# Operand of the filler matmuls that keep the tensor engine busy during the first score-maxima group

A Trainium2 kernel in raw Bass, reviewed for correctness before it was run.

## The reference

~~~python
import numpy as np
import jax
import jax.numpy as jnp
def _softmax(x, axis=-1):
    return jax.nn.softmax(x, axis=axis)
def _gelu(x):
    return jax.nn.gelu(x, approximate=True)
def _silu(x):
    return jax.nn.silu(x)
def _sigmoid(x):
    return jax.nn.sigmoid(x)
def _layernorm(x, axis=-1, eps=1e-05):
    m = jnp.mean(x, axis=axis, keepdims=True)
    v = jnp.var(x, axis=axis, keepdims=True)
    return (x - m) / jnp.sqrt(v + eps)
def _scatter_add(tgt, idx, src, axis=0):
    return tgt.at[idx].add(src)
def _segment_sum(src, seg, n):
    return jax.ops.segment_sum(src, seg, n)
kernel_name = 'mk_decoder_postln_d1_seqx_r8_f3f241'
def setup_inputs(seed: int=0):
    np.random.seed(seed)
    _w = jnp.asarray
    def _rec_inputs():
        import jax
        import jax.numpy as jnp
        _rk = jax.random.key(seed)
        x = 0.0001212 + 1 * jax.random.normal(jax.random.fold_in(_rk, 1), (4, 256, 256), jnp.float32)
        _lenS = 256 - jax.random.randint(jax.random.fold_in(_rk, 7), (4,), 0, max(1, 256 // 4) + 1, jnp.int32)
        _lenS2 = 256 - jax.random.randint(jax.random.fold_in(_rk, 8), (4,), 0, max(1, 256 // 4) + 1, jnp.int32)
        _ctx_2048P = jax.random.normal(jax.random.fold_in(_rk, 11), (4, 16, 256), jnp.float32)
        _ctx_2048c = jax.random.dirichlet(jax.random.fold_in(_rk, 511), 0.3 * jnp.ones((16,), jnp.float32), (4, 256))
        _ctx_2048t = jnp.einsum('bsk,bkd->bsd', _ctx_2048c, _ctx_2048P)
        _ctx_2048t = _ctx_2048t * jax.lax.rsqrt(jnp.mean(jnp.square(_ctx_2048t)) + 1e-12) * 0.953939
        ctx_2048 = 0.000173663 + 1.0001 * (_ctx_2048t + 0.3 * jax.random.normal(jax.random.fold_in(_rk, 611), (4, 256, 256), jnp.float32))
        return (x, ctx_2048)
    x, ctx_2048 = _rec_inputs()
    def _L0_attn_setup():
        import jax, jax.numpy as jnp
        import numpy as np
        D_MODEL = 256
        N_HEADS = 32
        N_KV_HEADS = 8
        D_K = D_MODEL // N_HEADS
        REPS = N_HEADS // N_KV_HEADS
        B, S = (2, 256)
        key = jax.random.key(seed)
        ks = jax.random.split(key, 6)
        sd = 1.0 / np.sqrt(D_MODEL)
        return {'x': jax.random.normal(ks[0], (B, S, D_MODEL), jnp.float32), 'Wq': jax.random.normal(ks[1], (D_MODEL, N_HEADS * D_K), jnp.float32) * sd, 'bq': jnp.zeros((N_HEADS * D_K,), jnp.float32), 'Wk': jax.random.normal(ks[2], (D_MODEL, N_KV_HEADS * D_K), jnp.float32) * sd, 'bk': jnp.zeros((N_KV_HEADS * D_K,), jnp.float32), 'Wv': jax.random.normal(ks[3], (D_MODEL, N_KV_HEADS * D_K), jnp.float32) * sd, 'bv': jnp.zeros((N_KV_HEADS * D_K,), jnp.float32), 'Wo': jax.random.normal(ks[4], (N_HEADS * D_K, D_MODEL), jnp.float32) * sd, 'bo': jnp.zeros((D_MODEL,), jnp.float32)}
    _L0_attn_all = _L0_attn_setup()
    _L0_attn_in = {k: v for k, v in _L0_attn_all.items() if k in ('Wq', 'bq', 'Wk', 'bk', 'Wv', 'bv', 'Wo', 'bo')}
    del _L0_attn_all
    def _L0_xattn_setup():
        import jax, jax.numpy as jnp
        import numpy as np
        B_DIM, T_DIM, C_DIM = (16, 128, 256)
        def _wkv(w, u, k, v):
            Bn, Tn, Cn = k.shape
            NEG_INF = jnp.float32(-1e+38)
            def step(carry, kv_t):
                p, q, o = carry
                kt, vt = kv_t
                no = jnp.maximum(o, u + kt)
                A = jnp.exp(o - no)
                E = jnp.exp(u + kt - no)
                y = (A * p + E * vt) / (A * q + E)
                no2 = jnp.maximum(w + o, kt)
                A2 = jnp.exp(w + o - no2)
                E2 = jnp.exp(kt - no2)
                return ((A2 * p + E2 * vt, A2 * q + E2, no2), y)
            init = (jnp.zeros((Bn, Cn), k.dtype), jnp.zeros((Bn, Cn), k.dtype), jnp.full((Bn, Cn), NEG_INF, k.dtype))
            kT = jnp.moveaxis(k, 1, 0)
            vT = jnp.moveaxis(v, 1, 0)
            _, yT = jax.lax.scan(step, init, (kT, vT))
            return jnp.moveaxis(yT, 0, 1)
        key = jax.random.key(seed)
        k1, k2, k3, k4 = jax.random.split(key, 4)
        w = -jnp.exp(jax.random.normal(k1, (C_DIM,), jnp.float32))
        u = jax.random.normal(k2, (C_DIM,), jnp.float32)
        k = jax.random.normal(k3, (B_DIM, T_DIM, C_DIM), jnp.float32)
        v = jax.random.normal(k4, (B_DIM, T_DIM, C_DIM), jnp.float32)
        return {'B': B_DIM, 'T': T_DIM, 'C': C_DIM, 'w': w, 'u': u, 'k': k, 'v': v}
    _L0_xattn_all = _L0_xattn_setup()
    _L0_xattn_in = {k: v for k, v in _L0_xattn_all.items() if k in ('w', 'u')}
    del _L0_xattn_all
    def _L0_ffn_setup():
        import jax, jax.numpy as jnp
        import numpy as np
        HID = 256
        INTER = 1024
        NEXP = 8
        TOPK = 2
        EPS = 1e-05
        def _mock_fused_moe(x, selected_experts, routing_weights, expert_weight):
            y = jnp.einsum('bsh,hd->bsd', x, expert_weight)
            scale = routing_weights.sum(axis=-1, keepdims=True)
            return y * scale
        key = jax.random.key(seed)
        ks = jax.random.split(key, 6)
        s = lambda fan_in: 1.0 / np.sqrt(fan_in)
        return {'hidden_states': jax.random.normal(ks[0], (4, 512, HID), dtype=jnp.float32), 'gate_w': jax.random.uniform(ks[1], (HID, NEXP), jnp.float32, -s(HID), s(HID)), 'up_w': jax.random.uniform(ks[2], (HID, INTER), jnp.float32, -s(HID), s(HID)), 'down_w': jax.random.uniform(ks[3], (INTER, HID), jnp.float32, -s(INTER), s(INTER)), 'expert_weight': jax.random.normal(ks[4], (HID, HID), dtype=jnp.float32), 'ln_gamma': jnp.ones((HID,), jnp.float32), 'ln_beta': jnp.zeros((HID,), jnp.float32)}
    _L0_ffn_all = _L0_ffn_setup()
    _L0_ffn_in = {k: v for k, v in _L0_ffn_all.items() if k in ('gate_w', 'up_w', 'down_w', 'expert_weight', 'ln_gamma', 'ln_beta')}
    del _L0_ffn_all
    return {'x': x, 'ctx_2048': ctx_2048, 'L0_attn_Wq': _L0_attn_in['Wq'], 'L0_attn_bq': _L0_attn_in['bq'], 'L0_attn_Wk': _L0_attn_in['Wk'], 'L0_attn_bk': _L0_attn_in['bk'], 'L0_attn_Wv': _L0_attn_in['Wv'], 'L0_attn_bv': _L0_attn_in['bv'], 'L0_attn_Wo': _L0_attn_in['Wo'], 'L0_attn_bo': _L0_attn_in['bo'], 'L0_xattn_w': _L0_xattn_in['w'], 'L0_xattn_u': _L0_xattn_in['u'], 'L0_ffn_gate_w': _L0_ffn_in['gate_w'], 'L0_ffn_up_w': _L0_ffn_in['up_w'], 'L0_ffn_down_w': _L0_ffn_in['down_w'], 'L0_ffn_expert_weight': _L0_ffn_in['expert_weight'], 'L0_ffn_ln_gamma': _L0_ffn_in['ln_gamma'], 'L0_ffn_ln_beta': _L0_ffn_in['ln_beta']}
def reference(x, ctx_2048, L0_attn_Wq, L0_attn_bq, L0_attn_Wk, L0_attn_bk, L0_attn_Wv, L0_attn_bv, L0_attn_Wo, L0_attn_bo, L0_xattn_w, L0_xattn_u, L0_ffn_gate_w, L0_ffn_up_w, L0_ffn_down_w, L0_ffn_expert_weight, L0_ffn_ln_gamma, L0_ffn_ln_beta):
    import jax
    import jax.numpy as jnp
    def _L0_attn_ref(x, Wq, bq, Wk, bk, Wv, bv, Wo, bo):
        import jax, jax.numpy as jnp
        import numpy as np
        D_MODEL = 256
        N_HEADS = 32
        N_KV_HEADS = 8
        D_K = D_MODEL // N_HEADS
        REPS = N_HEADS // N_KV_HEADS
        B, S = (2, 256)
        b, s, _ = x.shape
        Q = (x @ Wq + bq).reshape(b, s, N_HEADS, D_K).transpose(0, 2, 1, 3)
        K = (x @ Wk + bk).reshape(b, s, N_KV_HEADS, D_K).transpose(0, 2, 1, 3)
        V = (x @ Wv + bv).reshape(b, s, N_KV_HEADS, D_K).transpose(0, 2, 1, 3)
        K = jnp.repeat(K, REPS, axis=1)
        V = jnp.repeat(V, REPS, axis=1)
        scores = jnp.einsum('bhqd,bhkd->bhqk', Q, K) / jnp.sqrt(jnp.float32(D_K))
        attn = jax.nn.softmax(scores, axis=-1)
        out = jnp.einsum('bhqk,bhkd->bhqd', attn, V)
        out = out.transpose(0, 2, 1, 3).reshape(b, s, N_HEADS * D_K)
        return out @ Wo + bo
    def _L0_xattn_ref(B, T, C, w, u, k, v):
        import jax, jax.numpy as jnp
        import numpy as np
        B_DIM, T_DIM, C_DIM = (16, 128, 256)
        def _wkv(w, u, k, v):
            Bn, Tn, Cn = k.shape
            NEG_INF = jnp.float32(-1e+38)
            def step(carry, kv_t):
                p, q, o = carry
                kt, vt = kv_t
                no = jnp.maximum(o, u + kt)
                A = jnp.exp(o - no)
                E = jnp.exp(u + kt - no)
                y = (A * p + E * vt) / (A * q + E)
                no2 = jnp.maximum(w + o, kt)
                A2 = jnp.exp(w + o - no2)
                E2 = jnp.exp(kt - no2)
                return ((A2 * p + E2 * vt, A2 * q + E2, no2), y)
            init = (jnp.zeros((Bn, Cn), k.dtype), jnp.zeros((Bn, Cn), k.dtype), jnp.full((Bn, Cn), NEG_INF, k.dtype))
            kT = jnp.moveaxis(k, 1, 0)
            vT = jnp.moveaxis(v, 1, 0)
            _, yT = jax.lax.scan(step, init, (kT, vT))
            return jnp.moveaxis(yT, 0, 1)
        return _wkv(w, u, k, v)
    def _L0_ffn_ref(hidden_states, gate_w, up_w, down_w, expert_weight, ln_gamma, ln_beta):
        import jax, jax.numpy as jnp
        import numpy as np
        HID = 256
        INTER = 1024
        NEXP = 8
        TOPK = 2
        EPS = 1e-05
        def _mock_fused_moe(x, selected_experts, routing_weights, expert_weight):
            y = jnp.einsum('bsh,hd->bsd', x, expert_weight)
            scale = routing_weights.sum(axis=-1, keepdims=True)
            return y * scale
        residuals = hidden_states
        logits = jnp.einsum('bsh,he->bse', hidden_states, gate_w)
        routing_weights, selected_experts = jax.lax.top_k(logits, TOPK)
        h = jnp.einsum('bsh,hi->bsi', residuals, up_w)
        h = jnp.square(jax.nn.relu(h))
        shared_out = jnp.einsum('bsi,ih->bsh', h, down_w)
        moe_out = _mock_fused_moe(hidden_states, selected_experts, routing_weights, expert_weight)
        y = shared_out + moe_out
        mu = y.mean(axis=-1, keepdims=True)
        var = jnp.mean(jnp.square(y - mu), axis=-1, keepdims=True)
        return (y - mu) * jax.lax.rsqrt(var + EPS) * ln_gamma + ln_beta
    x = _layernorm(x + _L0_attn_ref(x, L0_attn_Wq, L0_attn_bq, L0_attn_Wk, L0_attn_bk, L0_attn_Wv, L0_attn_bv, L0_attn_Wo, L0_attn_bo), axis=-1)
    x = _layernorm(x + _L0_xattn_ref(4, 256, 256, L0_xattn_w, L0_xattn_u, x, ctx_2048), axis=-1)
    x = _layernorm(x + _L0_ffn_ref(x, L0_ffn_gate_w, L0_ffn_up_w, L0_ffn_down_w, L0_ffn_expert_weight, L0_ffn_ln_gamma, L0_ffn_ln_beta), axis=-1)
    return x
_drawn_inputs = setup_inputs
def setup_inputs(seed=0):
    import zlib
    import numpy as np
    out = dict(_drawn_inputs(seed))
    spreads = {'L0_attn_bq': (0.0, 0.679),
     'L0_attn_bk': (0.0, 0.8),
     'L0_attn_bv': (0.0, 0.1),
     'L0_attn_bo': (0.0, 0.1),
     'L0_ffn_ln_gamma': (1.0, 0.2),
     'L0_ffn_ln_beta': (0.0, 0.1)}
    factors = {}
    for name, (base, spread) in spreads.items():
        noise = np.random.default_rng([zlib.crc32(name.encode()), seed]).standard_normal(out[name].shape)
        drawn = base * np.exp(spread * noise) if base else spread * noise
        out[name] = jnp.asarray(drawn.astype(out[name].dtype))
    for name, factor in factors.items():
        out[name] = (out[name] * factor).astype(out[name].dtype)
    return out
~~~

## The kernel before

This version failed with a data race:

~~~text
RaceCondition: Single-core race (core 0)
WRITE(q_rows0) without proper synchronization with prior op READ(q_rows0) which is PE instruction #83, but this WRITE is only synchronized with PE instructions through #80. The current op is SDMA packets on HWDGE queue of SP (qSPDynamicHW) engines 0,1,2,3,4,5,6,7,8,9,10,11,12,13,14,15 (#11 on engine 0).
Prior Instruction I-394 :  PE Matmult wait:S[s_qrow0]>=2 out=[dt.float32@ps_exp0_set:[[512, 128], [1, 512]]] in=[dt.bfloat16@q_rows0_set:[[4096, 64], [256, 4], [1, 128]], dt.bfloat16@k_rows0_set:[[1024, 64], [1, 128]]] start_tensor_calc=True stop_tensor_calc=True tile_size=(64, 128) tile_position=(0, 0) 
Current Instruction I-70 :  SP DMACopy wait:S[s_a_read]>=3 out=[dt.bfloat16@q_rows0_set+24576:[[32768, 16], [256, 8], [1, 128]]] in=[dt.bfloat16@max_t_set:[[256, 128], [1, 1], [1, 128]]] queue=qSPDynamicHW mode=Copy oob_is_err=True cce_op=AluOpType.bypass single_packet=False ant_dge_precooked=False  update:S[s_mrows0_0]+=16
~~~

Parts that the change does not touch are left out, as marked.

~~~python
import concourse.bass as bass
from concourse import mybir
from contextlib import ExitStack
import numpy as np
def decoder_layer(nc, x, x_cols, ctx_cols, w_qk, w_post, up_w, down_w, out):
    fp32, bf16 = mybir.dt.float32, mybir.dt.bfloat16
    ALU = mybir.AluOpType
    ACT = mybir.ActivationFunctionType
    AX = mybir.AxisListType.X
    B, T, D = out.shape
    P = 128
    TT = T // P
    CT = D // P
    HD = 8
    KVD = 64
    NG = KVD // HD
    REP = D // KVD
    GS = 4
    NSET = NG // GS
    HS = GS * REP
    PARTS = 3
    HT = 2
    HALF = P // HT
    HH = HS // HT
    JH = GS // HT
    BLOCKS = [(0, 0), (0, 1), (1, 0), (0, 2), (1, 1), (2, 0)]
    SCALE = float(np.float32(1.0) / np.sqrt(np.float32(HD)))
    NI = 8
    NE = 8
    EPS = 1e-5
    NEG = -1e38
    ONE_PAIR = 1.0 + 2.0 ** -9 - 2.0 ** -16
    UNITS = 16
    PERIOD = TT * UNITS
    GROUPS = TT * B
    CHUNKS = [(b, (h,)) for b in range(B) for h in range(TT)]
    NC = len(CHUNKS)
    WIDE = sum(b < B - 1 for b, tiles in CHUNKS)
    PAIRING = 15
    AT = {
# ... lines 41 to 204 left out
    WARM = 8
    RAMP = range(3, 14)
    TICKS = range(max(max(v) for v in AT.values()) + 1)
    SQ_POOL = ()
    LOAD_AFTER = (0, 0, 0, 0, 0, 12, 24, 0, 0, 40, 0, 0, 0, 0)
    PARCELS = ((0,), (1,))
    NP = len(PARCELS)
    SCORE_MAX, SCORE_EXP, MAX_OF, EXP_OF = ({tick: n for n, tick in enumerate(AT[name])}
# ... lines 213 to 225 left out
    DOWN_PARTS = 4
    ectx = ExitStack()
    with ectx:
        def sb(name, shape, dt=fp32):
            return ectx.enter_context(nc.sbuf_tensor(name, shape, dt))
        def ps(name, shape, dt=fp32):
            return ectx.enter_context(nc.psum_tensor(name, shape, dt))
        def sem(name):
            return ectx.enter_context(nc.semaphore(name))
# ... lines 235 to 242 left out
        KV_COLS = CT * 2 * KVD + NSET + 1
# ... lines 244 to 249 left out
        VECS = CT * (2 * D + NE)
# ... lines 251 to 264 left out
        k_rest, v_t = [kv[0:KVD] for kv in kv_rest], [kv[KVD:2 * KVD] for kv in kv_rest]
        q_rows = [sb(f"q_rows{b}", [P, NSET, HH, T], bf16) for b in range(B)]
        k_rows = [sb(f"k_rows{b}", [P, NSET * JH, T], bf16) for b in range(B)]
        sel_q = flat(up_sb[:, :, :]).bitcast(bf16)[:, 0:PARTS * P * HD].rearrange("p (a x i r) -> p a x i r", a=PARTS, x=HH, r=HD)
        sel_k = flat(down_sb[:, :, :]).bitcast(bf16)[0:KVD, 0:PARTS * KVD * HD] \
# ... lines 270 to 276 left out
        max_t = sb("max_t", [P, NSET, P], bf16)
        probs = [sb(f"probs{i}", [P, REP * P]) for i in range(8)]
        heads_t = [sb(f"heads_t{i}", [P, REP * P]) for i in range(2)]
        inv_sum = sb("inv_sum", [P, NSET, REP * GS])
        att = sb("att", [P, TT, CT, P])
        att_t = sb("att_t", [P, CT, T])
# ... lines 283 to 314 left out
        ps_max = [ps(f"ps_max{i}", [P, 2, T]) for i in range(2)]
        ps_exp = [ps(f"ps_exp{i}", [P, REP * P]) for i in range(2)]
        ps_heads = [ps(f"ps_heads{i}", [P, REP * P]) for i in range(2)]
        ps_a = ps("ps_a", [P, 2 * T])
        ps_b = ps("ps_b", [P, 2 * T])
# ... lines 320 to 388 left out
        A_BY = in_order([(name, b) for name in ("k", "q0", "q1", "v") for b in range(B)
# ... lines 390 to 392 left out
        A_USE = {use: i for i, use in enumerate(A_BY)}
# ... lines 394 to 400 left out
            return k // 4, JH * tile + k // 2 % 2, k % 2
        def first_step(use):
            name, p = use
            return (f"up{2 * int(name[1])}" if name[0] == "u" else f"{name}_0" if name[0] == "d" else name), p
        ffn_banks = [ps_b[:, :], flat(ps_max[0][:, :, :]), flat(ps_max[1][:, :, :]), ps_exp[0][:, :], ps_exp[1][:, :],
                     ps_heads[0][:, :]]
        def ffn_bank(name, p):
            if p < WIDE:
                return 0
            if name.startswith("u"):
                return 3 + int(name[1:]) % 2
            return {"expert0": 1, "expert1": 2, "down0": 0, "down1": 5}[name]
        FFN_USES = [(name, p) for p in range(NC)
                    for name in [f"expert{i}" for i in CHUNKS[p][1]] + [f"u{u}" for u in range(up_count(p))]
                    + [f"down{i}" for i in CHUNKS[p][1]]]
        FFN_USE = {}
        for k in range(len(ffn_banks)):
            uses = sorted((use for use in FFN_USES if ffn_bank(*use) == k),
                          key=lambda use: AT[first_step(use)[0]][use[1]])
            FFN_USE.update({use: i for i, use in enumerate(uses)})
        def ffn_filled(engine, name, p):
            engine.wait_ge(s_ffn[ffn_bank(name, p)], FFN_USE[name, p] + 1)
        def ffn_read(engine, name, p):
            engine.wait_ge(s_ffn_read[ffn_bank(name, p)], FFN_USE[name, p] + 1)
        def down_part(p, i):
            k = ffn_bank(f"down{i}", p)
            return ffn_banks[k][:, i * D:i * D + D] if p < WIDE else ffn_banks[k][:, 0:D]
        def ups_before(p):
            return sum(up_count(q) for q in range(p))
        def downs_read(engine, p):
            for i in CHUNKS[p][1]:
                ffn_read(engine, f"down{i}", p)
        def stores(p, i):
            return sum(CHUNKS[q][1][0] == i for q in range(p))
        def stored(engine, p):
            i = CHUNKS[p][1][0]
            engine.wait_ge(s_store[i], 16 * stores(p + 1, i))
        def chunk_done(engine, sems, p):
            engine.wait_ge(sems[p >= WIDE], p + 1 - WIDE * (p >= WIDE))
        def routes_before(p, i):
            return sum(i in CHUNKS[q][1] for q in range(p))
        def units_up_to(s, sets):
            return UNITS * s + max(i for i in range(UNITS) if maxima_of(i)[0] in sets) + 1
        def of_sets(tile, sets):
            return tile[:, sets[0]:sets[-1] + 1]
        def row_block(rows, r):
            return rows[r::HD]
        def q_row_copies(engine, b, g, qp, among=range(PARTS)):
            for r, block in enumerate(BLOCKS):
                if block[0] == qp and block[1] in among:
                    engine.dma_start(row_block(q_rows[b][:, g], r), q_parts[b % 2][:, qp, g, :]) \
                        .then_inc(s_rows[b][g], 16)
        def k_row_copies(engine, b, kp):
            for r, block in enumerate(BLOCKS):
                if block[1] == kp:
                    engine.dma_start(row_block(k_rows[b][:, :, :], r), k_parts[b % 2][:, kp, :]) \
                        .then_inc(s_krows[b], 16)
        def rows_of_part(side, part):
            return [r for r, block in enumerate(BLOCKS) if block[side] == part]
        def runs(rows):
            return [rows[0:2], rows[2:]] if len(rows) > 2 else [rows]
        def picked(ap, rows):
            return ap[:, :, :, rows[0]:rows[-1] + 1:max(rows[-1] - rows[0], 1)]
        def selector(engine_copy, sel, side, n, heads, done):
            for part in range(PARTS):
                for rows in runs(rows_of_part(side, part)):
                    if rows:
                        src = ident[0:n, 0:n].rearrange("p (i x r) -> p x i r", x=heads, r=1)
                        engine_copy(picked(sel[:, part], rows),
                                    src.broadcast_to([n, heads, n // heads, len(rows)])).then_inc(done, 1)
        SEL_COPIES = sum(len([r for r in runs(rows_of_part(0, part)) if r]) for part in range(PARTS))
        k_banks = [ps_b, ps_exp[1]]
        q_banks = [ps_exp[0], ps_heads[0], ps_b, ps_exp[1]]
        def q_bank(b, g):
            return ps_heads[g][:, 0:T] if b == 0 else ps_a[:, 0:T]
        block = ectx.enter_context(nc.Block())
        @block.sync
        def _(sp):
            def load(j):
                tiles = ((x_t[1], x_cols[1], s_xt[1]), (x_t[2], x_cols[2], s_xt[2]), (x_t[3], x_cols[3], s_xt[3]),
                         (x_in[0], x[0], s_x[0]), (ctx_t[0], ctx_cols[0], s_ctx[0]),
                         (post_sb, w_post, s_w_post), (up_sb, up_w, s_up), (x_in[1], x[1], s_x[1]), (ctx_t[1], ctx_cols[1], s_ctx[1]),
                         (down_sb, down_w, s_down), (x_in[2], x[2], s_x[2]), (ctx_t[2], ctx_cols[2], s_ctx[2]),
                         (x_in[3], x[3], s_x[3]), (ctx_t[3], ctx_cols[3], s_ctx[3]))
                dst, src, done = tiles[j]
                if j == 3:
                    sp.wait_ge(s_rows[0][1], 16 * len(BLOCKS))
                if LOAD_AFTER[j]:
                    sp.wait_ge(s_max, LOAD_AFTER[j])
                sp.dma_start(dst[:] if len(dst.shape) == 2 else flat(dst[:, :, :]), src).then_inc(done, 16)
            sp.dma_start(flat(x_t[0][:, :, :]), x_cols[0]).then_inc(s_xt[0], 16)
            sp.dma_start(qk_sb[:, KV_COLS:], w_qk[:, KV_COLS:]).then_inc(s_wq, 16)
            for tick in TICKS:
                for b in range(B):
                    for kp, done in enumerate((s_k1, s_k2, s_k3)):
                        if b >= 1 and AT[f"kc{kp}"][b] == tick:
                            sp.wait_ge(s_ones, 2 * b)
                            sp.wait_ge(done, b + 1)
                            k_row_copies(sp, b, kp)
                    for g in range(NSET):
                        for qp, done in enumerate((s_q1, s_q2, s_q3)):
                            if (b >= 1 or g >= 1) and AT[f"qc{g}{qp}"][b] == tick:
                                if b == 0:
                                    sp.wait_ge(s_q0_zero, 1)
                                else:
                                    sp.wait_ge(s_ones, 2 * b)
                                sp.wait_ge(done[g], b + 1)
                                q_row_copies(sp, b, g, qp)
                for j in range(14):
                    if AT["load"][j] == tick:
                        load(j)
                for s in range(GROUPS):
                    b, h = s // TT, s % TT
                    for n, sets in enumerate(PARCELS):
                        if AT[f"mc{n}"][s] == tick:
                            a_done(sp, (f"m{n}", s))
                            for g in sets:
                                sp.dma_start(row_block(q_rows[b][:, g, :, h * P:h * P + P], len(BLOCKS)),
                                             max_t[:, g, :]).then_inc(s_mrows[s % 3][g], 16)
                for p, (b, tiles) in enumerate(CHUNKS):
                    if AT["store"][p] == tick:
                        chunk_done(sp, s_out, p)
                        if len(tiles) == TT:
                            sp.dma_start(out[b].rearrange("(t p) c -> p t c", p=P), y_out[:]).then_inc(s_store[tiles[0]], 16)
                        else:
                            i = tiles[0]
                            sp.dma_start(out[b, i * P:i * P + P, :], y_out[:, i, :]).then_inc(s_store[tiles[0]], 16)
            for i in range(TT):
                sp.wait_ge(s_store[i], 16 * stores(NC, i))
        @block.tensor
        def _(pe):
            def open_a(use):
                if A_USE[use] >= 1:
                    a_done(pe, A_BY[A_USE[use] - 1])
            def open_ffn(name, p):
                k, n = ffn_bank(name, p), FFN_USE[name, p]
                if n >= 1:
                    pe.wait_ge(s_ffn_read[k], n)
                elif k in (1, 2):
                    pe.wait_ge(s_max, UNITS * GROUPS)
                elif k in (3, 4):
                    pe.wait_ge(s_exp, UNITS * GROUPS)
                elif k == 5:
                    pe.wait_ge(s_att, GROUPS - 1)
            def transposes(src, p):
                n = width(p)
                for c in range(CT):
                    for k, i in enumerate(CHUNKS[p][1]):
                        last = nc.tensor.transpose(ps_a[:, c * n + k * P:c * n + k * P + P],
                                                   src[:, i, c * P:c * P + P], ident[:, :])
                last.then_inc(s_a, 1)
            def maxima_unit(s, i):
                n, b, h = UNITS * s + i, s // TT, s % TT
                g, j, half = maxima_of(i)
                at, jj = HALF * (j // JH), j % JH
                if b == 0:
                    if h == 0 and i % 8 == 0:
                        pe.wait_ge(s_krow0, g + 1)
                    if h == 0 and g == 0:
                        pe.wait_ge(s_qrow0, 2 * jj + half + 1)
                elif h == 0 and i == 0:
                    pe.wait_ge(s_krows[b], 16 * len(BLOCKS))
                if h == 0 and i % 8 == 0 and (b >= 1 or g >= 1):
                    pe.wait_ge(s_rows[b][g], 16 * len(BLOCKS))
                if n >= 2:
                    pe.wait_ge(s_max, n - 1)
                for r in range(2):
                    last = nc.tensor.matmul(ps_max[n % 2][:, r, :],
                                            q_rows[b][at:at + HALF, g, REP * jj + 2 * half + r, h * P:h * P + P],
                                            k_rows[b][at:at + HALF, JH * g + jj, :], start=True, stop=True)
                last.then_inc(s_max_mm, 1)
            def exp_unit(s, i):
                n, b, h = UNITS * s + i, s // TT, s % TT
                g, kt, j = i // 8, (i // 4) % 2, i % 4
                at, jj = HALF * (j // JH), j % JH
                if i % 8 == 0:
                    pe.wait_ge(s_mrows[s % 3][g], 16 * (s // 3 + 1))
                if n >= 2:
                    pe.wait_ge(s_exp, n - 1)
                nc.tensor.matmul(ps_exp[n % 2][:, :], k_rows[b][at:at + HALF, JH * g + jj, kt * P:kt * P + P],
                                 q_rows[b][at:at + HALF, g, REP * jj:REP * jj + REP, h * P:h * P + P],
                                 start=True, stop=True).then_inc(s_exp_mm, 1)
            def pv_group(s, i):
                n, b = 4 * s + i, s // TT
                g, kt = i // 2, i % 2
                if s % TT == 0 and i == 0:
                    a_done(pe, ("v", b))
                pe.wait_ge(s_exp, 4 * n + 4)
                if i == 0 and s < 2:
                    pe.wait_ge(s_qrest[s], 1)
                if i == 0 and s >= 2:
                    pe.wait_ge(s_att, s - 1)
                for j in range(GS):
                    at = (NSET * kt + g) * (GS * 32 + HS) + 32 * j - HS * g
                    last = nc.tensor.matmul(ps_heads[s % 2][32 * j:32 * j + 32, :], flat(v_cols[b][:, :, :])[:, at:at + 32],
                                            probs[(4 * n + j) % 8][:, :], start=(i == 0), stop=(i == 2 * NSET - 1))
                last.then_inc(s_pv, 1)
            def keep_busy():
                pe.wait_ge(s_krow0, 1)
                pe.wait_ge(s_qrow0, 2)
                nc.tensor.matmul(ps_exp[0][:, :], k_rows[0][0:HALF, 0, 0:P], q_rows[0][0:HALF, 0, 0:REP, 0:P],
                                 start=True, stop=True)
            def idle_matmul(src):
                nc.tensor.matmul(ps_exp[0][:, :], src[:, 0:P], src[:, 0:P].rearrange("p (a t) -> p a t", a=1)
                                 .broadcast_to([P, REP, P]), start=True, stop=True)
            pe.wait_ge(s_warm, 1)
            for i in range(WARM):
                idle_matmul(flat(max_t[:, :, :]))
            pe.wait_ge(s_ident, 2)
            for tick in TICKS:
                n = SCORE_EXP.get(tick)
                if n is not None:
                    exp_unit(n // UNITS, n % UNITS)
                n = SCORE_MAX.get(tick)
                if n is not None:
                    maxima_unit(n // UNITS, n % UNITS)
                    if n in RAMP:
                        keep_busy()
                for kp, done in enumerate((s_k1, s_k2, s_k3)):
                    if AT["ksel"][kp] == tick:
                        pe.wait_ge(done, 1)
                        if kp == 0:
                            pe.wait_ge(s_sel_k, SEL_COPIES)
                        for x in range(NSET * JH):
                            ins = nc.tensor.matmul(k_banks[x // 2][:, x % 2 * T:x % 2 * T + T],
                                                   sel_k[:, kp, x].rearrange("p i r -> p (i r)"), k_parts[0][:, kp, :],
                                                   start=(kp == 0 and x % 2 == 0),
                                                   stop=(kp == PARTS - 1 and x % 2 == 1))
                            if kp == PARTS - 1 and x % 2 == 1:
                                ins.then_inc(s_ksel, 1)
                for x, bank in enumerate(q_banks):
                    for qp, done in enumerate((s_q1, s_q2, s_q3)):
                        if AT[f"qsel{x}"][qp] == tick:
                            pe.wait_ge(done[0], 1)
                            if x == 0 and qp == 0:
                                pe.wait_ge(s_sel_q, SEL_COPIES)
                            if x == 1 and qp == 0:
                                pe.wait_ge(s_qrest[0], 1)
                            if x >= 2 and qp == 0:
                                pe.wait_ge(s_krow0, x - 1)
                            for y in range(2):
                                ins = nc.tensor.matmul(bank[:, y * T:y * T + T], sel_q[:, qp, 2 * x + y].rearrange("p i r -> p (i r)"),
                                                       q_parts[0][:, qp, 0, :],
                                                       start=(qp == 0 and y == 0), stop=(qp == PARTS - 1 and y == 1))
                            if qp == PARTS - 1:
                                ins.then_inc(s_qsel, 1)
                for b in range(B):
                    if AT["k"][b] == tick:
                        if b == 0:
                            pe.wait_ge(s_wkv, 16)
                        open_a(("k", b))
                        pe.wait_ge(s_xt[b], 16)
                        for c in range(CT):
                            last = nc.tensor.matmul(ps_a[:, 0:T], wkv_cols[:, c, :], x_t[b][:, c, :],
                                                    start=(c == 0), stop=(c == CT - 1))
                        last.then_inc(s_a, 1)
                    for g in range(NSET):
                        if AT[f"q{g}"][b] == tick:
                            if b == 0:
                                pe.wait_ge(s_wq, 16)
                            else:
                                open_a((f"q{g}", b))
                            pe.wait_ge(s_xt[b], 16)
                            for c in range(CT):
                                last = nc.tensor.matmul(q_bank(b, g), wq_cols[:, c, g * P:g * P + P],
                                                        x_t[b][:, c, :], start=(c == 0), stop=(c == CT - 1))
                            last.then_inc(s_q0 if b == 0 else s_a, 1)
                    if AT["v"][b] == tick:
                        open_a(("v", b))
                        a_done(pe, ("k", b))
                        for i in range(TT):
                            last = nc.tensor.transpose(ps_a[:, i * KVD:i * KVD + KVD], v_t[b % 2][:, i * P:i * P + P],
                                                       ident[KVD:P, KVD:P])
                        last.then_inc(s_a, 1)
                for s in range(GROUPS):
                    for n, sets in enumerate(PARCELS):
                        if AT[f"m{n}"][s] == tick:
                            open_a((f"m{n}", s))
                            pe.wait_ge(s_mparts[n], s + 1)
                            for g in sets:
                                last = nc.tensor.transpose(ps_a_bf[:, g * P:g * P + P],
                                                           maxima_hi[s % 2][:, g].rearrange("p u a h -> p (u a h)"),
                                                           ident_bf[:, :])
                            last.then_inc(s_a, 1)
                    for i in range(2 * NSET):
                        if AT[f"pv{i}"][s] == tick:
                            pv_group(s, i)
                    if AT["ht"][s] == tick:
                        pe.wait_ge(s_heads, s + 1)
                        for r in range(REP):
                            last = nc.tensor.transpose(ps_heads[s % 2][:, r * P:r * P + P],
                                                       heads_t[s % 2][:, r * P:r * P + P], ident[:, :])
                        last.then_inc(s_headst, 1)
                for p, (b, tiles) in enumerate(CHUNKS):
                    n = width(p)
                    if AT["att"][p] == tick:
                        open_a(("att", p))
                        pe.wait_ge(s_att, TT * b + tiles[-1] + 1)
                        for c in range(CT):
                            for k, i in enumerate(tiles):
                                last = nc.tensor.transpose(ps_a[:, c * n + k * P:c * n + k * P + P], att[:, i, c, :],
                                                           ident[:, :])
                        last.then_inc(s_a, 1)
                    if AT["op"][p] == tick:
                        if p == 0:
                            pe.wait_ge(s_w_post, 16)
                        open_a(("op", p))
                        a_done(pe, ("att", p))
                        for k, i in enumerate(tiles):
                            for c in range(CT):
                                last = nc.tensor.matmul(ps_a[:, k * D:k * D + D], att_t[:, c, i * P:i * P + P],
                                                        wo_sb[:, c, :], start=(c == 0), stop=(c == CT - 1))
                        last.then_inc(s_a, 1)
                    if AT["x1"][p] == tick:
                        open_a(("x1", p))
                        chunk_done(pe, s_x1, p)
                        transposes(x1[b % 2], p)
                    if AT["yt"][p] == tick:
                        open_a(("yt", p))
                        pe.wait_ge(s_y, p + 1)
                        for k, i in enumerate(tiles):
                            for c in range(CT):
                                last = nc.tensor.transpose(ps_a[:, k * D + c * P:k * D + c * P + P],
                                                           y_t[:, c, i * P:i * P + P], ident[:, :])
                        last.then_inc(s_a, 1)
                    if AT["x2"][p] == tick:
                        open_a(("x2", p))
                        chunk_done(pe, s_x2, p)
                        transposes(x2[b % 2], p)
                    for i in tiles:
                        if AT[f"expert{i}"][p] == tick:
                            open_ffn(f"expert{i}", p)
                            k = ffn_bank(f"expert{i}", p)
                            a_done(pe, ("x2", p))
                            for c in range(CT):
                                last = nc.tensor.matmul(ffn_banks[k][:, 0:D + NE], x2_t[:, c, i * P:i * P + P],
                                                        expert_sb[:, c, :], start=(c == 0), stop=(c == CT - 1))
                            last.then_inc(s_ffn[k], 1)
                    per_bank = NI // up_count(p)
                    for u in range(up_count(p)):
                        for half in range(2):
                            if AT[f"up{2 * u + half}"][p] != tick:
                                continue
                            if p == 0 and u == 0:
                                pe.wait_ge(s_up, 16)
                            k = ffn_bank(f"u{u}", p)
                            if half == 0:
                                open_ffn(f"u{u}", p)
                                a_done(pe, ("x2", p))
                            for v in range(half * per_bank // 2, (half + 1) * per_bank // 2):
                                m = per_bank * u + v
                                for c in range(CT):
                                    last = nc.tensor.matmul(ffn_banks[k][:, v * n:v * n + n],
                                                            up_sb[:, c, m * P:m * P + P], x2_t[:, c, columns_of(p)],
                                                            start=(c == 0), stop=(c == CT - 1))
                            if half == 1:
                                last.then_inc(s_ffn[k], 1)
                    for i in tiles:
                        for part in range(DOWN_PARTS):
                            if AT[f"down{i}_{part}"][p] != tick:
                                continue
                            if p == 0 and part == 0:
                                pe.wait_ge(s_down, 16)
                            if part == 0 and (i == tiles[0] or p >= WIDE):
                                open_ffn(f"down{i}", p)
                            ms = NI // DOWN_PARTS
                            for m in range(part * ms, (part + 1) * ms):
                                if i == tiles[0] and m % per_bank == 0:
                                    pe.wait_ge(s_inner, ups_before(p) + m // per_bank + 1)
                                last = nc.tensor.matmul(down_part(p, i), inner_t[:, m, i * P:i * P + P],
                                                        down_sb[:, m, :], start=(m == 0), stop=(m == NI - 1))
                            if part == DOWN_PARTS - 1:
                                last.then_inc(s_ffn[ffn_bank(f"down{i}", p)], 1)
        @block.scalar
        def _(act):
            def evacuate(use, dst):
                a_filled(act, use)
                nc.scalar.activation(dst, ps_a[:, 0:CT * width(use[1])].rearrange("p (c t) -> p c t", c=CT),
                                     ACT.Copy).then_inc(s_a_read, 1)
            def affine(dst, src, k, i):
                return nc.scalar.activation(dst, src, ACT.Identity, scale=rstd[k][:, i:i + 1],
                                            bias=offset[k][:, i:i + 1])
            def normalise(k, p, src, dst, done):
                act.wait_ge(s_offset[k], p + 1)
                for i in CHUNKS[p][1]:
                    last = affine(dst[:, i, :], src[:, i, :], k, i)
                last.then_inc(done, 1)
            act.dma_start(qk_sb[:, 0:KV_COLS], w_qk[:, 0:KV_COLS]).then_inc(s_wkv, 16)
            nc.scalar.preload_act_table_set("natural_log_exp_and_others")
            act.wait_ge(s_ident, 1)
            act.wait_ge(s_sel_zero, 1)
            selector(lambda dst, src: nc.scalar.activation(dst, src, ACT.Copy), sel_q, 0, P, HH, s_sel_q)
            for tick in TICKS:
                n = EXP_OF.get(tick)
                if n is not None:
                    act.wait_ge(s_exp_mm, n + 1)
                    if n >= 8:
                        act.wait_ge(s_pv, (n - 8) // 4 + 1)
                    nc.scalar.activation(probs[n % 8][:, :], ps_exp[n % 2][:, :], ACT.Exp,
                                         scale=SCALE).then_inc(s_exp, 1)
                for x in range(2):
                    if AT["kev"][x] == tick:
                        act.wait_ge(s_ksel, x + 1)
                        act.wait_ge(s_one_row, 1)
                        nc.scalar.activation(flat(k_rows[0][:, 2 * x:2 * x + 2, :]), k_banks[x][:, :],
                                             ACT.Identity, bias=one_row[:, 0:1]).then_inc(s_krow0, 1)
                for x in range(4):
                    if AT["qev"][x] == tick:
                        act.wait_ge(s_qsel, x + 1)
                        nc.scalar.activation(flat(q_rows[0][:, 0, 2 * x:2 * x + 2, :]), q_banks[x][:, :],
                                             ACT.Copy).then_inc(s_qrow0, 1)
                for b in range(B):
# ... lines 813 to 948 left out
        def _(gp):
# ... lines 950 to 969 left out
            for tick in TICKS:
                for b in range(1, B):
                    if AT["clear_k"][b] == tick:
                        gp.memset(flat(k_rows[b][:, :, :]).bitcast(fp32), ONE_PAIR).then_inc(s_ones, 1)
                    if AT["clear_q"][b] == tick:
                        gp.memset(q_rows[b][:].rearrange("p g h t -> p (g h t)").bitcast(fp32), 0.0).then_inc(s_ones, 1)
                    if AT["clear_v"][b] == tick:
                        own(gp.memset(v_cols[b][:], 0.0))
# ... lines 978 to 1114 left out
        def _(dve):
# ... lines 1116 to 1148 left out
            nc.vector.tensor_reduce(one_row[:, :], ident[:, :].rearrange("p (i r) -> p r i", r=HD)[:, len(BLOCKS):len(BLOCKS) + 1, :],
                                    AX, ALU.max).then_inc(s_one_row, 1)
            nc.vector.memset(q_rows[0][:, 1], 0.0).then_inc(s_q0_zero, 1)
            for tick in TICKS:
                n = MAX_OF.get(tick)
                if n is not None:
# ... lines 1155 to 1157 left out
                    if i == 0 and s >= 2:
                        for k in range(NP):
                            a_filled(dve, (f"m{k}", s - 2))
                    at = REP * (j % JH) + 2 * half
                    nc.vector.tensor_reduce(maxima[s % 2][:, g, j // JH, 0, at:at + 2], ps_max[n % 2][:, :, :], AX,
                                            ALU.max, negate=True).then_inc(s_max, 1)
# ... lines 1164 to 1193 left out
                for s in range(GROUPS):
# ... lines 1195 to 1210 left out
                    if AT["hn"][s] == tick:
# ... lines 1212 to 1220 left out
                        nc.vector.tensor_tensor(
                            att[:, h, :, :].rearrange("p g (x d) -> p g x d", d=HD), view[:, :, :, 0:HD],
                            inv_sum[:, :, :].rearrange("p g (x d) -> p g x d", d=1)
                            .broadcast_to([P, NSET, REP * GS, HD]), ALU.mult).then_inc(s_att, 1)
                for p, (b, tiles) in enumerate(CHUNKS):
                    cols, n = columns_of(p), width(p)
# ... lines 1227 to 1375 left out
INPUTS = ["x", "x_cols", "ctx_cols", "w_qk", "w_post", "up_w", "down_w"]
# ... lines 1377 to 1406 left out
def kernel(**inputs):
# ... lines 1408 to 1413 left out
    for name in INPUTS:
        a = np.ascontiguousarray(laid[name])
        arrays[f"in_{name}"] = a
        args.append(nc.dram_tensor(f"in_{name}", a.shape, mybir.dt.from_np(a.dtype), kind="ExternalInput").ap())
    args.append(nc.dram_tensor("out_y", shape, mybir.dt.float32, kind="ExternalOutput").ap())
# ... lines 1419 to 1422 left out
~~~

## The change

During the first group of score maxima, the tensor engine issues a filler matmul after each unit in `RAMP`, so that it does not fall idle while VectorE reduces. The filler writes `ps_exp[0]`, which nothing needs before the first exp unit. The change takes its moving operand from the second 128 columns of `q_rows[0]`, set 0, instead of the first. The negated row maxima of group 0 are copied into the first 128 columns, so the filler no longer reads what that copy writes.

~~~diff
--- before.py
+++ after.py
@@ -597,9 +597,9 @@
                 last.then_inc(s_pv, 1)
             def keep_busy():
                 pe.wait_ge(s_krow0, 1)
                 pe.wait_ge(s_qrow0, 2)
-                nc.tensor.matmul(ps_exp[0][:, :], k_rows[0][0:HALF, 0, 0:P], q_rows[0][0:HALF, 0, 0:REP, 0:P],
+                nc.tensor.matmul(ps_exp[0][:, :], k_rows[0][0:HALF, 0, 0:P], q_rows[0][0:HALF, 0, 0:REP, P:2 * P],
                                  start=True, stop=True)
             def idle_matmul(src):
                 nc.tensor.matmul(ps_exp[0][:, :], src[:, 0:P], src[:, 0:P].rearrange("p (a t) -> p a t", a=1)
                                  .broadcast_to([P, REP, P]), start=True, stop=True)
~~~

## The check

The check is the build for the chip, then a run in the instruction-level simulator with its race detector on. The run must end, and the outputs must be finite and agree with the reference within bounds. The ways it can end:

A. it passes
B. a data race: two accesses to the same memory (SBUF, PSUM or DRAM) that nothing orders, a PSUM bank conflict among them
C. a semaphore race: a wait that different increments can meet, or an increment or clear that is not ordered with a wait and can change what the wait sees
D. deadlock or hang: instructions wait on each other for ever, whether the build finds the cycle, the simulator stops, or the run times out
E. NaN or inf turns up in an output or on the way
F. wrong values: finite, but they differ from the reference by more than the check allows
G. a read of memory that was never written or still holds another tile's data, or an access out of bounds
H. the build refuses the kernel: no space, an operand or instruction that the hardware rules do not allow, or a check of the builder such as low-precision accumulation
I. the chip stops the program with an error

## The review, before the run

**What the old report says.** The DMA writes `q_rows0` at offset 24576 = 6·4096, with 16 partitions of stride 8, 8 heads and 128 columns. That is `mc0` of group 0: rows 6::8, set 0, columns 0:128. The reader is `keep_busy` (output `ps_exp0`, wait `s_qrow0>=2`).

Matmul counts fit this reading, if k of batch 1 comes first. There are 8 warm-up, 2 for k of batch 0, 4 for q0/q1, 12 for `ksel`, 24 for `qsel`, 2 for k of batch 1, 20 for maxima units 0–9 and 7 fillers (n = 3–9), which makes 79. The `m0` transpose is then #80, unit 10 is #81–82 and its filler is #83. Fillers n = 10–13 therefore follow the transpose that releases the DMA.

**New read against the group 0 copy.** The filler now reads partitions 0–63, heads 0–3, columns 128–255 of set 0. Per partition that is 128–255, 384–511, 640–767 and 896–1023. The copy writes 0–127, 256–383 and so on. The two share rows and interleave, but have no byte in common. This is safe if overlap is judged on the exact pattern; a bounding-interval test would still complain.

**New read against the group 1 copy.** `mc0` of s = 1 does write these columns. It waits on `a_done(sp, ("m0", 1))`, so on a PE transpose that waits for `s_mparts[0]` to reach 2. That needs set 0 maxima of group 1, units 16–23. The last filler is n = 13, earlier in PE order. The Trainium skill's PSUM page says matmuls start and complete in program order, so the transpose's increment covers every filler.

**Other writers of that slice.** `q_row_copies` for b = 0 runs only for g ≥ 1. The VectorE memset is `q_rows[0][:, 1]`, and `clear_q` starts at b = 1. Only the ACT evacuation `flat(q_rows[0][:, 0, 2 * x:2 * x + 2, :])` remains. It fills all 256 columns on all 128 partitions, two heads per x. Heads 0–3 are x = 0 and 1, exactly `pe.wait_ge(s_qrow0, 2)`. The new columns are therefore written and ordered. Evacuations x = 2, 3 touch heads 4–7 only.

**Stationary operand.** `k_rows[0][0:HALF, 0, 0:P]` comes from `kev` x = 0, covered by `s_krow0 >= 1`. Batch 0 has no later writer in the code shown.

**Waits.** In unit n = 3, `maxima_unit` already needs `s_qrow0 >= 2` (jj = 0, half = 1), so the filler's waits block nothing new. No increment changes, so there is no new deadlock or semaphore ambiguity.

**Bank `ps_exp[0]`.** `q_banks[0]` is the same bank. ACT's read of it precedes the first increment of `s_qrow0`, and its accumulation is closed by then. `start=True` therefore destroys nothing live. Exp unit 0 comes later on the same engine and also starts afresh.

**Least trusted place.** `keep_busy` has no wait on `s_exp`. If exp unit 0 were issued at or before the tick of maxima unit 13, the next filler would overwrite `ps_exp[0]` while ACT reads it. The exp ticks are in the part left out. The old run stopped before exp unit 0, which waits for the reported DMA, so it proves nothing here.

Estimate: the `m0` transpose comes at about n = 9 and the copy costs about 2 µs. A VectorE reduce of 512 PSUM values takes about 0.66 µs, from the cycle table on the Trainium skill's VectorE page. That puts exp unit 0 near n = 13–14. The end of `RAMP` at 14 fits exps beginning at unit 14, where the exp is issued before the maxima unit and no filler follows.

**Shapes and numerics.** The operand is [64, 4, 128], 512 columns and one bank, with the same strides at offset 128; the end, 2P = 256, equals T. The filler's result is discarded, so values in outputs do not change. Code after the old stopping point is untouched but was not exercised by that run.

A 0.81, B 0.12, C 0.01, D 0.01, E 0.005, F 0.025, G 0.01, H 0.005, I 0.005.

Forecast: A

## The result

The version passed the check. It also gave the right result on a Trainium2 chip.

## Why

**What the earlier run decides.** The failing pair was the DMA write of `max_t` into `q_rows0` and a PE read that waits on `S[s_qrow0]>=2`. `exp_unit(0, 0)` has the same operands and the same bank, but its wait would be on `s_mrows`, so the reader is `keep_busy`. The copy was ordered only through PE #80, and the read was #83. The change leaves every wait, increment and instruction in place and moves only the columns of that read. The copy is therefore no better ordered against the later fillers than before. The pair passes because it no longer shares a byte.

**Disjoint bytes.** `q_rows[0]` holds 2·8·256 = 4096 elements per partition. The copy starts at 24576 = 6·4096, takes every eighth partition, and writes 8 heads of 128 columns at step 256, so it covers columns 0–127 of each head. The filler now reads `q_rows[0][0:HALF, 0, 0:REP, P:2 * P]`, columns 128–255 of heads 0–3. The two patterns interleave on shared partitions. The pass shows that such an interleaving was not reported as an overlap.

**The new columns are written in time.** Heads 0–3 come from the first two trips of `flat(q_rows[0][:, 0, 2 * x:2 * x + 2, :])`, each with all 256 columns. `pe.wait_ge(s_qrow0, 2)` covers exactly these. Heads 4–7 come from the evacuations x = 2 and 3, which this wait does not cover. Taking set 1 would have met the DMAs of `q_row_copies`, on which the fillers of units 3 to 7 do not wait.

**The group 1 copy.** `mc0` of group 1 does write columns 128–255 of set 0. Maxima units of group 1 read the same place through `h * P:h * P + P`, so the copy must already wait for them, by `a_done(sp, (f"m{n}", s))`. The fillers end at n = 13 with `RAMP = range(3, 14)`, before unit 16 on the same in-order engine, so the same wait covers them. A `RAMP` running well into group 1 would bring the old race back one group later (not run).

**The bank `ps_exp[0]`.** It also served as `q_banks[0]`. ACT's read of it precedes the first increment of `s_qrow0`, and the filler waits for the second. The remaining risk is a filler placed after exp unit 0 and before ACT has finished reading that bank, since `keep_busy` does not wait on `s_exp`.

The old report narrows this. Exp unit 0 waits for the very DMA that was reported, and #83 had already been issued, so exp unit 0 stands after #83 in PE order. By the review's count #83 is the filler of unit 10, which leaves only those of units 11 to 13. The passing run shows no unordered pair there and right values.

**Numerics.** The filler uses `start=True`. If every filler precedes exp unit 0, as the pass indicates, its product is read by nobody and its operand cannot change an output.

**Not settled.** The exp ticks are in lines left out, so whether units 11–13 precede exp unit 0 in code order is inferred from the pass. The count that makes #83 unit 10 assumes the order of the left-out schedule. Whether the fillers save time is not shown.

## On a chip

This version also gave the right result on a Trainium2 chip, so the simulator and the chip agree on the verdict for the runs made. In general the Trainium skill's PSUM page says that two engines on one bank and quadrant at once raise an error and can spoil data, and `keep_busy` has no wait on `s_exp` of its own, so a changed schedule would have to be checked again.

## The review in hindsight

The forecast was right. The deciding step was "The two share rows and interleave, but have no byte in common", worked out from the strides in the report, together with the check that the new columns belong to the group 1 copy, which waits behind later PE work. Matching heads 0–3 to `s_qrow0 >= 2` closed the uninitialised-read question.

One passage is weaker. On `ps_exp[0]` the review says the old run "proves nothing here". It does show something: exp unit 0 waits for the reported DMA, and #83 came before that DMA, so exp unit 0 follows #83. With the review's own count only the fillers of units 11–13 stayed doubtful. The estimate in microseconds that came next could not settle the point, because safety there depends on instruction order and waits.

## What to carry to other kernels

When a race is cured by moving a read to another slice instead of adding a wait, do three things: show from strides that the old writer misses the new slice, find every writer of the new slice, and check that the existing waits put the read after the writes it needs and hold the next write of the slice until the read is done. Filler work needs the same audit as real work, because the race detector reports its reads even when the result is thrown away. A race report also numbers the earlier access in its engine's order, which can bound where later instructions of that engine stand.
